# A change to a kernel

A Trainium2 kernel in raw Bass. Each change is traced through the code before it is run; then its result is given, and at the end why.

## The inputs

From the reference program:

~~~python
kernel_name = 'mk_cond_resid_d4_seqx_r8_59fc8a'
~~~

The reference program's inputs, by name, type and shape:

~~~text
x: float32 [2, 512, 128]
cond_8: float32 [2, 8]
L0_cond_W_base: float32 [128, 128]
L0_cond_b_base: float32 [128]
L0_cond_As: float32 [8, 16, 128]
L0_cond_Bs: float32 [8, 128, 16]
L1_cond_skill_gate: float32 [8, 128, 512]
L1_cond_skill_up: float32 [8, 128, 512]
L1_cond_skill_down: float32 [8, 512, 128]
L1_cond_shared_gate: float32 [128, 512]
L1_cond_shared_up: float32 [128, 512]
L1_cond_shared_down: float32 [512, 128]
L2_cond_weight: float32 [8, 128, 128]
L2_cond_mask: float32 [128, 128]
L2_cond_bias: float32 [128]
L3_cond_weight: float32 [8, 128, 128]
L3_cond_mask: float32 [128, 128]
L3_cond_bias: float32 [128]
~~~

## The kernel

This version passes the check below.

~~~python
from contextlib import ExitStack
import concourse.bass as bass
from concourse import mybir
ALU = mybir.AluOpType
ACT = mybir.ActivationFunctionType
AX_X = mybir.AxisListType.X
F32 = mybir.dt.float32
F32R = mybir.dt.float32r
BF16 = mybir.dt.bfloat16
U32 = mybir.dt.uint32
P = 128
LORA_SCALING = 32.0 / 16
def cond_resid_kernel(
    nc: bass.Bass,
    x: bass.AP,
    cond: bass.AP,
    w_base: bass.AP,
    b_base: bass.AP,
    lora_a: bass.AP,
    lora_b: bass.AP,
    skill_gate: bass.AP,
    skill_up: bass.AP,
    skill_down: bass.AP,
    shared_gate: bass.AP,
    shared_up: bass.AP,
    shared_down: bass.AP,
    w_l2: bass.AP,
    mask_l2: bass.AP,
    bias_l2: bass.AP,
    w_l3: bass.AP,
    mask_l3: bass.AP,
    bias_l3: bass.AP,
    out: bass.AP,
):
    B, T, D = x.shape
    E = cond.shape[1]
    R = lora_a.shape[1]
    I = skill_gate.shape[2]
    assert D == P and E * R == P and T == 4 * P and B == 2
    NT = T // P
    NC = I // P
    UNITS = [(b, k) for b in range(B) for k in range(3)]
    STEPS = len(UNITS) * NC
    HALF = STEPS // B
    GATES = 2
    UPS = 3
    GELUS = 3
    H_SLOTS = 4
    LAG = 2
    NSETS = 1 + 2 * B
    BL = 2
    Q = P // BL
    SQ = 32
    QD = P // SQ
    def weight_set(b, k):
        return 0 if k == 0 else 2 * b + k
    ctx = ExitStack()
    with ctx:
        def sb(name, shape, dt=F32):
            return ctx.enter_context(nc.sbuf_tensor(name, shape, dt))
        def sem(name):
            return ctx.enter_context(nc.semaphore(name))
        ident = sb("ident", [P, P])
        tiny = sb("tiny", [P, 2])
        x_nat = sb("x_nat", [P, B, NT, D])
        xT = sb("xT", [P, T])
        xT_hi = sb("xT_hi", [P, T], F32R)
        xT_lo = sb("xT_lo", [P, T], F32R)
        a_sb = sb("a_sb", [P, D])
        b_nat = sb("b_nat", [Q, E, BL * R])
        wbase_sb = sb("wbase_sb", [P, D])
        b_lr = sb("b_lr", [Q, BL, E, R])
        bT = sb("bT", [P, P])
        a_w = sb("a_w", [P, B, D])
        own_group = sb("own_group", [P, 1, E])
        cond_own = sb("cond_own", [P, B, E])
        cond_col = sb("cond_col", [P, B])
        lora_scale = sb("lora_scale", [P, B])
        w0_eff = sb("w0_eff", [P, B, P])
        w0_hi = sb("w0_hi", [P, P], F32R)
        w0_lo = sb("w0_lo", [P, P], F32R)
        bias0_row = sb("bias0_row", [1, P])
        bias0 = sb("bias0", [P, 1])
        cond_row = sb("cond_row", [P, B, E])
        top_val = sb("top_val", [P, B, 8])
        top_idx = sb("top_idx", [P, B, 8], U32)
        top_dif = sb("top_dif", [P, B, 1])
        top_tanh = sb("top_tanh", [P, B, 1])
        route_w = sb("route_w", [P, B, 2])
        x1 = sb("x1", [P, B, T])
        x1_hi = sb("x1_hi", [P, B, T], F32R)
        x1_lo = sb("x1_lo", [P, B, T], F32R)
        w_raw = sb("w_raw", [P, NSETS, 3, I])
        w_hi = sb("w_hi", [P, NSETS, 3, I], F32R)
        w_lo = sb("w_lo", [P, NSETS, 3, I], F32R)
        gelu_g = sb("gelu_g", [P, GELUS, T])
        h_last = sb("h_last", [P, T])
        h_hi = sb("h_hi", [P, H_SLOTS, T], F32R)
        h_lo = sb("h_lo", [P, H_SLOTS, T], F32R)
        gw = sb("gw", [P, 2, E, P])
        mask_nat = sb("mask_nat", [P, 2, 1, P])
        wmask = sb("wmask", [P, 2, B, P])
        wres = sb("wres", [P, B, P])
        a3_turned = sb("a3_turned", [P, B, P])
        a3T = sb("a3T", [P, B, P])
        w23 = sb("w23", [P, B, P])
        bias2_col = sb("bias2_col", [P, 1])
        bias3_row = sb("bias3_row", [P, 1, P])
        bias2_terms = sb("bias2_terms", [P, B, P])
        terms_hi = sb("terms_hi", [P, B, P], F32R)
        terms_lo = sb("terms_lo", [P, B, P], F32R)
        ones_r = sb("ones_r", [P, P], F32R)
        bias23 = sb("bias23", [P, B, P])
        x2_part = sb("x2_part", [P, T])
        x2T = sb("x2T", [P, B, T])
        out_raw = sb("out_raw", [P, NT // 2, D])
        out_sb = sb("out_sb", [P, B, NT, D])
        ones_bf16 = nc.const_aps.tensor(1.0, (P, T), BF16)
        def bank(name):
            return ctx.enter_context(nc.psum_tensor(name, [P, T], F32))
        gate_ps = [bank(f"gate_ps{i}") for i in range(GATES)]
        up_ps = [bank(f"up_ps{i}") for i in range(UPS)]
        acc_ps = [bank(f"acc_ps{b}") for b in range(B)]
        misc_ps = bank("misc_ps")
        busy_ps = acc_ps[1]
        bT_ps = misc_ps
        xT_ps = [[gate_ps[0], gate_ps[1]], [acc_ps[1], acc_ps[1]]]
        w0_ps = [up_ps[0], misc_ps]
        x1_ps = [[up_ps[2], acc_ps[0]], [acc_ps[1]]]
        bias0_ps = acc_ps[0][:, T // 2:T // 2 + 1]
        wsum_ps = misc_ps[:].rearrange("p (l b t) -> p l b t", l=2, b=B)
        fold_ps = misc_ps
        last_ps = [gate_ps[0], up_ps[0]]
        out_ps = [[acc_ps[0], misc_ps], [gate_ps[1], up_ps[1]]]
        x_in = [sem(f"x_in{b}") for b in range(B)]
        condrow_in = sem("condrow_in")
        lora_a_in = sem("lora_a_in")
        lora_b_in = sem("lora_b_in")
        wbase_in = sem("wbase_in")
        bias0_in = sem("bias0_in")
        bias0_ps_ready = sem("bias0_ps_ready")
        bias0_ready = sem("bias0_ready")
        w_in = [[sem(f"w_in{s}_{m}") for m in range(3)] for s in range(NSETS)]
        gw_in = sem("gw_in")
        mask_in = sem("mask_in")
        bias2_in = sem("bias2_in")
        bias3_in = sem("bias3_in")
        out_done = sem("out_done")
        tiny_ready = sem("tiny_ready")
        ident_ready = sem("ident_ready")
        xT_ps_ready = sem("xT_ps_ready")
        xT_ready = sem("xT_ready")
        b_lr_ready = sem("b_lr_ready")
        bT_ps_ready = sem("bT_ps_ready")
        bT_ready = sem("bT_ready")
        select_step = sem("select_step")
        a_w0_ready = sem("a_w0_ready")
        a_w1_ready = sem("a_w1_ready")
        w0_ps_ready = sem("w0_ps_ready")
        w0_ready = sem("w0_ready")
        xT_hi_ready = sem("xT_hi_ready")
        xT_lo_ready = sem("xT_lo_ready")
        w0_hi_ready = sem("w0_hi_ready")
        w0_lo_ready = sem("w0_lo_ready")
        x1_ps_ready = sem("x1_ps_ready")
        x1_hi_ready = sem("x1_hi_ready")
        x1_lo_ready = sem("x1_lo_ready")
        x1_ready = sem("x1_ready")
        topk_step = sem("topk_step")
        top_tanh_ready = sem("top_tanh_ready")
        route_step = sem("route_step")
        w_hi_ready = sem("w_hi_ready")
        w_lo_ready = sem("w_lo_ready")
        gate_ready = sem("gate_ready")
        up_ready = sem("up_ready")
        gelu_done = sem("gelu_done")
        h_ready = sem("h_ready")
        h_hi_ready = sem("h_hi_ready")
        h_lo_ready = sem("h_lo_ready")
        down_done = sem("down_done")
        wsum_step = sem("wsum_step")
        wmask_ready = sem("wmask_ready")
        wres_ready = sem("wres_ready")
        a3_turned_ready = sem("a3_turned_ready")
        a3_ready = sem("a3_ready")
        w23_ps_ready = sem("w23_ps_ready")
        w23_ready = sem("w23_ready")
        ones_r_ready = sem("ones_r_ready")
        terms_ready = sem("terms_ready")
        terms_hi_ready = sem("terms_hi_ready")
        terms_lo_ready = sem("terms_lo_ready")
        bias23_ready = sem("bias23_ready")
        x2_part_ready = sem("x2_part_ready")
        last_down_done = sem("last_down_done")
        x2_ready = sem("x2_ready")
        out_ps_ready = sem("out_ps_ready")
        out_ready = sem("out_ready")
        out_raw_ready = sem("out_raw_ready")
        out00_ready = sem("out00_ready")
        act_out_done = sem("act_out_done")
        SPLIT_AT = {1 + 3 * n + m: (ws, m) for n, ws in enumerate(range(1, NSETS)) for m in range(3)}
        ROW1_IN, ROW1_SPLIT, ROW1_AT = 2, 3, 7
        SUMS_AT = {s: 2 if s in (10, 12, 14, 16) else 1 for s in range(6, 18)}
        MASK_AT, TURN_AT, FOLD_AT, X2_AT, W23_AT, OUT0_AT = 18, 19, 20, 21, 22, 23
        LAST = STEPS - 1
        SUMMED = LAST - 3
        def x1_columns(b, half):
            n = T // len(x1_ps[b])
            return slice(half * n, (half + 1) * n)
        def x1_halves(b):
            return sum(len(x1_ps[r]) for r in range(b + 1))
        TAIL_ORDER = (1, 0)
        HALVES = [slice(0, T // 2), slice(T // 2, T)]
        BUSY_AT_START = 35 * P
        block = ctx.enter_context(nc.Block())
        @block.sync
        def _(sp):
            x_v = x.rearrange("b (p n) d -> b p n d", n=NT)
            sp.dma_start(b_nat[:], lora_b.rearrange("e (q l) r -> q e (l r)", l=BL)).then_inc(lora_b_in, 16)
            sp.dma_start(x_nat[:, 0], x_v[0]).then_inc(x_in[0], 16)
            sp.dma_start(w_raw[:, 0, 2].rearrange("p (c d) -> p c d", c=NC),
                         shared_down.rearrange("(c p) d -> p c d", p=P)).then_inc(w_in[0][2], 16)
            sp.dma_start(x_nat[:, 1], x_v[1]).then_inc(x_in[1], 16)
            def fetch_experts(b):
                for k in range(2):
                    e = sp.value_load(top_idx[0:1, b, k:k + 1], min_val=0, max_val=E - 1)
                    s = weight_set(b, k + 1)
                    sp.dma_start(w_raw[:, s, 0], skill_gate[bass.ds(e, 1)].rearrange("a h i -> (a h) i")) \
                        .then_inc(w_in[s][0], 16)
                    sp.dma_start(w_raw[:, s, 1], skill_up[bass.ds(e, 1)].rearrange("a h i -> (a h) i")) \
                        .then_inc(w_in[s][1], 16)
                    sp.dma_start(w_raw[:, s, 2].rearrange("p (c d) -> p c d", c=NC),
                                 skill_down[bass.ds(e, 1)].rearrange("a (c p) d -> p (a c) d", p=P)) \
                        .then_inc(w_in[s][2], 16)
            sp.wait_ge(topk_step, 2 * B + 1)
            fetch_experts(0)
            sp.dma_start(mask_nat[:, 0, 0], mask_l2).then_inc(mask_in, 16)
            sp.dma_start(gw[:, 0], w_l2.rearrange("g o t -> o g t")).then_inc(gw_in, 16)
            w3_q = w_l3.rearrange("g (i a) (j b) -> j a (g i) b", i=QD, j=QD)
            mask3_q = mask_l3.rearrange("(i a) (j b) -> j a i b", i=QD, j=QD)
            for j in range(QD):
                sp.dma_start(gw[j * SQ:(j + 1) * SQ, 1].rearrange("a g (i b) -> a (g i) b", i=QD), w3_q[j]) \
                    .then_inc(gw_in, 16)
            sp.dma_start(bias2_col[:], bias_l2.rearrange("(p a) -> p a", a=1)).then_inc(bias2_in, 16)
            sp.dma_start(bias3_row[:, 0], bias_l3.partition_broadcast(P)).then_inc(bias3_in, 16)
            fetch_experts(1)
            for j in range(QD):
                sp.dma_start(mask_nat[j * SQ:(j + 1) * SQ, 1, 0].rearrange("a (i b) -> a i b", i=QD), mask3_q[j]) \
                    .then_inc(mask_in, 16)
            out_v = out.rearrange("b (p n) d -> b p n d", n=NT)
            first, second = slice(0, NT // 2), slice(NT // 2, NT)
            sp.wait_ge(out00_ready, 1)
            sp.dma_start(out_v[0][:, first], out_sb[:, 0, first]).then_inc(out_done, 16)
            sp.wait_ge(out_ready, 2)
            sp.dma_start(out_v[1][:, second], out_sb[:, 1, second]).then_inc(out_done, 16)
            sp.wait_ge(out_done, 2 * 16)
        @block.gpsimd
        def _(pool):
            nc.gpsimd.memset(tiny[:], 0.0).then_inc(tiny_ready, 1)
            nc.gpsimd.memset(ident[:], 0.0).then_inc(ident_ready, 1)
            pool.wait_ge(ident_ready, 1)
            nc.gpsimd.affine_select(out=ident[:], in_=ident[:], compare_op=ALU.not_equal, fill=1.0, base=0,
                                    pattern=[[-1, P]], channel_multiplier=1).then_inc(ident_ready, 1)
            pool.dma_start(w_raw[:, 0, 0], shared_gate).then_inc(w_in[0][0], 16)
            pool.dma_start(w_raw[:, 0, 1], shared_up).then_inc(w_in[0][1], 16)
            def split_lo(ws, m):
                pool.wait_ge(w_hi_ready, 3 * ws + m + 1)
                nc.gpsimd.tensor_tensor(w_lo[:, ws, m], w_raw[:, ws, m], w_hi[:, ws, m].bitcast(F32),
                                        ALU.subtract).then_inc(w_lo_ready, 1)
            def x1_whole(b):
                pool.wait_ge(x1_hi_ready, x1_halves(b))
                pool.wait_ge(x1_lo_ready, x1_halves(b))
                nc.gpsimd.tensor_tensor(x1[:, b], x1_hi[:, b].bitcast(F32), x1_lo[:, b].bitcast(F32), ALU.add) \
                    .then_inc(x1_ready, 1)
            pool.wait_ge(lora_a_in, 16)
            pool.wait_ge(select_step, 4)
            nc.gpsimd.tensor_tensor(a_w[:, 1], a_sb[:], lora_scale[:, 1:2].to_broadcast([P, D]), ALU.mult) \
                .then_inc(a_w1_ready, 1)
            for m in range(3):
                split_lo(0, m)
            for s in range(STEPS):
                if s in SPLIT_AT:
                    split_lo(*SPLIT_AT[s])
                if s == ROW1_SPLIT + 1:
                    pool.wait_ge(w0_ready, 2)
                    pool.wait_ge(w0_hi_ready, 1)
                    nc.gpsimd.tensor_tensor(w0_lo[:], w0_eff[:, 1], w0_hi[:].bitcast(F32), ALU.subtract) \
                        .then_inc(w0_lo_ready, 1)
                if s == ROW1_AT:
                    x1_whole(0)
                if s == HALF + 1:
                    x1_whole(1)
                if s == MASK_AT:
                    pool.wait_ge(wmask_ready, 1)
                    pool.wait_ge(ident_ready, 2)
                    nc.gpsimd.tensor_tensor(wres[:], wmask[:, 0],
                                            ident[:].rearrange("p (a t) -> p a t", a=1).to_broadcast([P, B, P]),
                                            ALU.add).then_inc(wres_ready, 1)
                if s == FOLD_AT:
                    nc.gpsimd.memset(ones_r[:].bitcast(F32), 1.0).then_inc(ones_r_ready, 1)
                    pool.wait_ge(a3_ready, 1)
                    pool.wait_ge(bias2_in, 16)
                    nc.gpsimd.tensor_scalar(bias2_terms[:], a3T[:], bias2_col[:, 0:1], None, ALU.mult) \
                        .then_inc(terms_ready, 1)
                    pool.wait_ge(terms_ready, 1)
                    nc.gpsimd.tensor_copy(terms_hi[:], bias2_terms[:]).then_inc(terms_hi_ready, 1)
                    pool.wait_ge(terms_hi_ready, 1)
                    nc.gpsimd.tensor_tensor(terms_lo[:], bias2_terms[:], terms_hi[:].bitcast(F32), ALU.subtract) \
                        .then_inc(terms_lo_ready, 1)
            pool.wait_ge(bias23_ready, 1)
            pool.wait_ge(out_raw_ready, 1)
            nc.gpsimd.tensor_tensor(out_sb[:, 0, 0:NT // 2], out_raw[:], bias23[:, 0:1].to_broadcast([P, NT // 2, P]),
                                    ALU.add).then_inc(out00_ready, 1)
        @block.scalar
        def _(act):
            act.dma_start(cond_row[:].rearrange("p b e -> p (b e)"),
                          cond.rearrange("b e -> (b e)").partition_broadcast(P)).then_inc(condrow_in, 16)
            act.dma_start(a_sb[:], lora_a.rearrange("e r c -> (e r) c")).then_inc(lora_a_in, 16)
            act.dma_start(wbase_sb[:], w_base).then_inc(wbase_in, 16)
            act.dma_start(bias0_row[:], b_base.rearrange("(a p) -> a p", a=1)).then_inc(bias0_in, 16)
            act.wait_ge(tiny_ready, 1)
            nc.scalar.activation(tiny[:, 1:2], tiny[:, 0:1], ACT.Gelu_apprx_tanh)
            act.wait_ge(lora_a_in, 16)
            act.wait_ge(select_step, 4)
            nc.scalar.activation(a_w[:, 0], a_sb[:], ACT.Copy, scale=lora_scale[:, 0:1]).then_inc(a_w0_ready, 1)
            for half in range(2):
                ts = slice(half * T // 2, (half + 1) * T // 2)
                act.wait_ge(xT_ps_ready, half + 1)
                nc.scalar.activation(xT[:, ts], xT_ps[0][half][:, ts], ACT.Copy).then_inc(xT_ready, 1)
            def w_split(s, m):
                act.wait_ge(w_in[s][m], 16)
                nc.scalar.activation(w_hi[:, s, m], w_raw[:, s, m], ACT.Copy).then_inc(w_hi_ready, 1)
            def x1_upper(b):
                act.wait_ge(bias0_ready, 1)
                for half, bank in enumerate(x1_ps[b]):
                    ts = x1_columns(b, half)
                    act.wait_ge(x1_ps_ready, 2 * b + half + 1)
                    nc.scalar.activation(x1_hi[:, b, ts], bank[:, 0:ts.stop - ts.start], ACT.Identity,
                                         bias=bias0[:, 0:1]).then_inc(x1_hi_ready, 1)
            act.wait_ge(bias0_ps_ready, 1)
            nc.scalar.activation(bias0[:], bias0_ps, ACT.Copy).then_inc(bias0_ready, 1)
            x1_upper(0)
            act.wait_ge(topk_step, B + 1)
            nc.scalar.activation(top_tanh[:], top_dif[:], ACT.Tanh, scale=0.5).then_inc(top_tanh_ready, 1)
            act.wait_ge(w_hi_ready, 2)
            w_split(0, 2)
            def h_upper(s):
                if s >= H_SLOTS:
                    act.wait_ge(down_done, s - H_SLOTS + 1)
                act.wait_ge(h_ready, s + 1)
                nc.scalar.activation(h_hi[:, s % H_SLOTS], up_ps[s % UPS][:], ACT.Copy).then_inc(h_hi_ready, 1)
            for s in range(STEPS):
                act.wait_ge(gate_ready, s + 1)
                if s >= GELUS:
                    act.wait_ge(h_ready, s - GELUS + 1)
                nc.scalar.activation(gelu_g[:, s % GELUS], gate_ps[s % GATES][:], ACT.Gelu_apprx_tanh) \
                    .then_inc(gelu_done, 1)
                if s >= 1:
                    h_upper(s - 1)
                if s in SPLIT_AT:
                    w_split(*SPLIT_AT[s])
                if s == ROW1_SPLIT:
                    act.wait_ge(xT_ps_ready, 3)
                    nc.scalar.activation(xT_hi[:], xT_ps[1][0][:], ACT.Copy).then_inc(xT_hi_ready, 1)
                if s == ROW1_SPLIT + 1:
                    act.wait_ge(w0_ready, 2)
                    nc.scalar.activation(w0_hi[:], w0_eff[:, 1], ACT.Copy).then_inc(w0_hi_ready, 1)
                if s == ROW1_AT + 1:
                    x1_upper(1)
            act.wait_ge(out_ps_ready, 1)
            nc.scalar.activation(out_raw[:].rearrange("p n o -> p (n o)"), out_ps[0][0][:, 0:T // 2], ACT.Copy) \
                .then_inc(out_raw_ready, 1)
            out_v = out.rearrange("b (p n) d -> b p n d", n=NT)
            first, second = slice(0, NT // 2), slice(NT // 2, NT)
            act.wait_ge(out_ready, 1)
            act.dma_start(out_v[0][:, second], out_sb[:, 0, second]).then_inc(act_out_done, 16)
            act.wait_ge(out_ready, 3)
            act.dma_start(out_v[1][:, first], out_sb[:, 1, first]).then_inc(act_out_done, 16)
            act.wait_ge(act_out_done, 2 * 16)
        @block.vector
        def _(dve):
            dve.wait_ge(ident_ready, 2)
            nc.vector.reduce_sum(own_group[:], ident[:].rearrange("p (a g o) -> p a g o", a=1, o=R), AX_X) \
                .then_inc(select_step, 1)
            dve.wait_ge(condrow_in, 16)
            dve.wait_ge(select_step, 1)
            nc.vector.tensor_tensor(cond_own[:], cond_row[:], own_group[:].to_broadcast([P, B, E]), ALU.mult) \
                .then_inc(select_step, 1)
            for b in range(B):
                nc.vector.max(top_val[:, b], cond_row[:, b]).then_inc(topk_step, 1)
            dve.wait_ge(select_step, 2)
            nc.vector.reduce_sum(cond_col[:], cond_own[:], AX_X).then_inc(select_step, 1)
            dve.wait_ge(topk_step, B)
            nc.vector.tensor_tensor(top_dif[:], top_val[:, :, 1:2], top_val[:, :, 0:1], ALU.subtract) \
                .then_inc(topk_step, 1)
            dve.wait_ge(select_step, 3)
            nc.vector.tensor_scalar(lora_scale[:], cond_col[:], LORA_SCALING, None, ALU.mult).then_inc(select_step, 1)
            dve.wait_ge(lora_b_in, 16)
            nc.vector.tensor_copy(b_lr[:], b_nat[:].rearrange("q e (l r) -> q l e r", l=BL)).then_inc(b_lr_ready, 1)
            for b in range(B):
                nc.vector.max_index(top_idx[:, b], top_val[:, b], cond_row[:, b]).then_inc(topk_step, 1)
            dve.wait_ge(bT_ps_ready, 1)
            nc.vector.tensor_copy(bT[:].rearrange("p (q l) -> p l q", l=BL),
                                  bT_ps[:, 0:P].rearrange("p (l q) -> p l q", l=BL)).then_inc(bT_ready, 1)
            def layer0_weight(b):
                dve.wait_ge(w0_ps_ready, b + 1)
                nc.vector.tensor_tensor(w0_eff[:, b], w0_ps[b][:, 0:P], ident[:], ALU.add).then_inc(w0_ready, 1)
            layer0_weight(0)
            def w_upper(m):
                dve.wait_ge(w_in[0][m], 16)
                nc.vector.tensor_copy(w_hi[:, 0, m], w_raw[:, 0, m]).then_inc(w_hi_ready, 1)
            def x1_lower(b, half):
                ts = x1_columns(b, half)
                dve.wait_ge(bias0_ready, 1)
                dve.wait_ge(x1_hi_ready, 2 * b + half + 1)
                nc.vector.scalar_tensor_tensor(x1_lo[:, b, ts], x1_ps[b][half][:, 0:ts.stop - ts.start], bias0[:, 0:1],
                                               x1_hi[:, b, ts].bitcast(F32), ALU.add, ALU.subtract) \
                    .then_inc(x1_lo_ready, 1)
            w_upper(0)
            x1_lower(0, 0)
            w_upper(1)
            x1_lower(0, 1)
            def routing_weights():
                dve.wait_ge(top_tanh_ready, 1)
                for k, sign in enumerate((-0.5, 0.5)):
                    nc.vector.tensor_scalar(route_w[:, :, k:k + 1], top_tanh[:], sign, 0.5, ALU.mult, ALU.add) \
                        .then_inc(route_step, 1)
            assert sum(SUMS_AT.values()) == B * E
            def group_sums(first, count):
                for n in range(first, first + count):
                    g, b = n // B, n % B
                    scalar = cond_row[:, b, g:g + 1]
                    dve.wait_ge(gw_in, (1 + QD) * 16)
                    if g == 0:
                        dve.wait_ge(w0_ready, 2)
                        nc.vector.tensor_scalar(wsum_ps[:, :, b], gw[:, :, g], scalar, None, ALU.mult) \
                            .then_inc(wsum_step, 1)
                    else:
                        dve.wait_ge(wsum_step, n - B + 1)
                        nc.vector.scalar_tensor_tensor(wsum_ps[:, :, b], gw[:, :, g], scalar, wsum_ps[:, :, b],
                                                       ALU.mult, ALU.add).then_inc(wsum_step, 1)
            def h_product(s):
                b, k = UNITS[s // NC]
                up = up_ps[s % UPS]
                dve.wait_ge(up_ready, s + 1)
                dve.wait_ge(gelu_done, s + 1)
                if k == 1:
                    dve.wait_ge(route_step, 2)
                if s == LAST:
                    for half in TAIL_ORDER:
                        ts = HALVES[half]
                        nc.vector.scalar_tensor_tensor(h_last[:, ts], up[:, ts], route_w[:, b, k - 1:k],
                                                       gelu_g[:, s % GELUS, ts], ALU.mult, ALU.mult).then_inc(h_ready, 1)
                        if half == TAIL_ORDER[0]:
                            h_lower(s - 1)
                elif k == 0:
                    nc.vector.tensor_tensor(up[:], up[:], gelu_g[:, s % GELUS], ALU.mult).then_inc(h_ready, 1)
                else:
                    nc.vector.scalar_tensor_tensor(up[:], up[:], route_w[:, b, k - 1:k], gelu_g[:, s % GELUS],
                                                   ALU.mult, ALU.mult).then_inc(h_ready, 1)
            def h_lower(s):
                if s >= H_SLOTS:
                    dve.wait_ge(down_done, s - H_SLOTS + 1)
                dve.wait_ge(h_ready, s + 1)
                dve.wait_ge(h_hi_ready, s + 1)
                nc.vector.tensor_tensor(h_lo[:, s % H_SLOTS], up_ps[s % UPS][:],
                                        h_hi[:, s % H_SLOTS].bitcast(F32), ALU.subtract).then_inc(h_lo_ready, 1)
            def output(b, half):
                m = NT // 2
                dve.wait_ge(out_ps_ready, 2 if b == 0 else 3 + TAIL_ORDER.index(half))
                nc.vector.tensor_tensor(out_sb[:, b, half * m:(half + 1) * m],
                                        out_ps[b][half][:, 0:m * P].rearrange("p (n o) -> p n o", n=m),
                                        bias23[:, b:b + 1].to_broadcast([P, m, P]), ALU.add).then_inc(out_ready, 1)
            routing_weights()
            for s in range(STEPS):
                h_product(s)
                if 1 <= s < LAST:
                    h_lower(s - 1)
                if s in SUMS_AT:
                    group_sums(sum(n for t, n in SUMS_AT.items() if t < s), SUMS_AT[s])
                if s == ROW1_SPLIT:
                    layer0_weight(1)
                if s == ROW1_SPLIT + 1:
                    dve.wait_ge(xT_ps_ready, 3)
                    dve.wait_ge(xT_hi_ready, 1)
                    nc.vector.tensor_tensor(xT_lo[:], xT_ps[1][0][:], xT_hi[:].bitcast(F32), ALU.subtract) \
                        .then_inc(xT_lo_ready, 1)
                if s == ROW1_AT + 1:
                    x1_lower(1, 0)
                if s == X2_AT:
                    dve.wait_ge(down_done, HALF)
                    dve.wait_ge(x1_ready, 1)
                    nc.vector.tensor_tensor(x2T[:, 0], acc_ps[0][:], x1[:, 0], ALU.add).then_inc(x2_ready, 1)
                if s == MASK_AT:
                    dve.wait_ge(mask_in, (1 + QD) * 16)
                    dve.wait_ge(wsum_step, B * E)
                    nc.vector.tensor_tensor(wmask[:], wsum_ps, mask_nat[:].to_broadcast([P, 2, B, P]), ALU.mult) \
                        .then_inc(wmask_ready, 1)
                if s == TURN_AT:
                    dve.wait_ge(wmask_ready, 1)
                    nc.vector.transpose(a3_turned[:].rearrange("p b o -> p (b o)"),
                                        wmask[:, 1].rearrange("p b t -> p (b t)")).then_inc(a3_turned_ready, 1)
                if s == FOLD_AT:
                    dve.wait_ge(a3_turned_ready, 1)
                    nc.vector.tensor_tensor(a3T[:], a3_turned[:],
                                            ident[:].rearrange("p (a t) -> p a t", a=1).to_broadcast([P, B, P]),
                                            ALU.add).then_inc(a3_ready, 1)
                if s == W23_AT:
                    dve.wait_ge(w23_ps_ready, 1)
                    nc.vector.tensor_copy(w23[:].rearrange("p b o -> p (b o)"), fold_ps[:, B * P:2 * B * P]) \
                        .then_inc(w23_ready, 1)
                    dve.wait_ge(bias3_in, 16)
                    nc.vector.tensor_tensor(bias23[:], fold_ps[:, 0:B * P].rearrange("p (b o) -> p b o", b=B),
                                            bias3_row[:].to_broadcast([P, B, P]), ALU.add).then_inc(bias23_ready, 1)
                if s == LAST - 1:
                    dve.wait_ge(down_done, SUMMED + 1)
                    dve.wait_ge(x1_ready, 2)
                    nc.vector.tensor_tensor(x2_part[:], acc_ps[1][:], x1[:, 1], ALU.add).then_inc(x2_part_ready, 1)
            dve.wait_ge(x2_part_ready, 1)
            for n, half in enumerate(TAIL_ORDER):
                ts = HALVES[half]
                dve.wait_ge(last_down_done, n + 1)
                nc.vector.tensor_tensor(x2T[:, 1, ts], last_ps[half][:, 0:T // 2], x2_part[:, ts], ALU.add) \
                    .then_inc(x2_ready, 1)
            dve.wait_ge(bias23_ready, 1)
            output(0, 1)
            for half in TAIL_ORDER:
                output(1, half)
        @block.tensor
        def _(pe):
            mm = nc.tensor.matmul
            def keep_busy(columns):
                for first in range(0, columns, T):
                    n = min(T, columns - first)
                    mm(busy_ps[:, 0:n], ones_bf16[:, 0:P], ones_bf16[:, 0:n], start=True, stop=True)
            def transpose_x(b, ns):
                pe.wait_ge(x_in[b], 16)
                for n in ns:
                    last = nc.tensor.transpose(xT_ps[b][2 * n // NT][:, n * P:(n + 1) * P], x_nat[:, b, n], ident[:])
                last.then_inc(xT_ps_ready, 1)
            def layer0_base(b):
                pe.wait_ge(wbase_in, 16)
                mm(w0_ps[b][:, 0:P], wbase_sb[:], ident[:], start=True, stop=False)
            def layer0_lora(b):
                pe.wait_ge(bT_ready, 1)
                pe.wait_ge((a_w0_ready, a_w1_ready)[b], 1)
                mm(w0_ps[b][:, 0:P], a_w[:, b], bT[:], start=False, stop=True).then_inc(w0_ps_ready, 1)
            def layer0_row0():
                pe.wait_ge(w0_ready, 1)
                for half, bank in enumerate(x1_ps[0]):
                    ts = x1_columns(0, half)
                    pe.wait_ge(xT_ready, half + 1)
                    if half == 1:
                        pe.wait_ge(bias0_ready, 1)
                    mm(bank[:, 0:ts.stop - ts.start], w0_eff[:, 0], xT[:, ts], start=True, stop=True) \
                        .then_inc(x1_ps_ready, 1)
            def layer0_row1():
                bank = x1_ps[1][0]
                pe.wait_ge(xT_hi_ready, 1)
                pe.wait_ge(w0_hi_ready, 1)
                pe.wait_ge(w0_lo_ready, 1)
                pe.wait_ge(xT_lo_ready, 1)
                mm(bank[:], w0_hi[:], xT_hi[:], start=True, stop=False)
                mm(bank[:], w0_lo[:], xT_hi[:], start=False, stop=False)
                mm(bank[:], w0_hi[:], xT_lo[:], start=False, stop=True).then_inc(x1_ps_ready, 1)
            keep_busy(BUSY_AT_START)
            pe.wait_ge(ident_ready, 2)
            pe.wait_ge(b_lr_ready, 1)
            for l in range(BL):
                last = nc.tensor.transpose(bT_ps[:, l * Q:(l + 1) * Q], b_lr[:, l].rearrange("q e r -> q (e r)"),
                                           ident[0:Q, 0:Q])
            last.then_inc(bT_ps_ready, 1)
            layer0_base(0)
            transpose_x(0, range(0, NT // 2))
            layer0_lora(0)
            transpose_x(0, range(NT // 2, NT))
            layer0_base(1)
            pe.wait_ge(bias0_in, 16)
            mm(bias0_ps, bias0_row[:], ident[0:1, 0:1], start=True, stop=True).then_inc(bias0_ps_ready, 1)
            layer0_row0()
            layer0_lora(1)
            HI_HI, HI_LO, LO_HI = range(3)
            def product(s, m, part, start, stop):
                b, k = UNITS[s // NC]
                ws, c = weight_set(b, k), s % NC
                cols = slice(c * P, (c + 1) * P)
                ps = (gate_ps[s % GATES], up_ps[s % UPS])[m]
                if start:
                    if m == 0 and s >= GATES:
                        pe.wait_ge(gelu_done, s - GATES + 1)
                    if m == 1 and s >= UPS:
                        pe.wait_ge(h_lo_ready, s - UPS + 1)
                if part == HI_HI:
                    pe.wait_ge(w_hi_ready, 3 * ws + m + 1)
                    pe.wait_ge(x1_hi_ready, x1_halves(b))
                    last = mm(ps[:], w_hi[:, ws, m, cols], x1_hi[:, b], start=start, stop=stop)
                elif part == HI_LO:
                    pe.wait_ge(w_lo_ready, 3 * ws + m + 1)
                    last = mm(ps[:], w_lo[:, ws, m, cols], x1_hi[:, b], start=start, stop=stop)
                else:
                    pe.wait_ge(x1_lo_ready, x1_halves(b))
                    last = mm(ps[:], w_hi[:, ws, m, cols], x1_lo[:, b], start=start, stop=stop)
                if stop:
                    last.then_inc((gate_ready, up_ready)[m], 1)
            def down(s):
                b, k = UNITS[s // NC]
                ws, c, i = weight_set(b, k), s % NC, s % H_SLOTS
                cols = slice(c * P, (c + 1) * P)
                pe.wait_ge(w_lo_ready, 3 * ws + 3)
                pe.wait_ge(h_hi_ready, s + 1)
                mm(acc_ps[b][:], w_hi[:, ws, 2, cols], h_hi[:, i], start=s % HALF == 0, stop=False)
                mm(acc_ps[b][:], w_lo[:, ws, 2, cols], h_hi[:, i], start=False, stop=False)
                pe.wait_ge(h_lo_ready, s + 1)
                mm(acc_ps[b][:], w_hi[:, ws, 2, cols], h_lo[:, i], start=False, stop=s in (HALF - 1, SUMMED)) \
                    .then_inc(down_done, 1)
            def down_apart(s):
                b, k = UNITS[s // NC]
                ws, c, i = weight_set(b, k), s % NC, s % H_SLOTS
                cols = slice(c * P, (c + 1) * P)
                pe.wait_ge(w_lo_ready, 3 * ws + 3)
                pe.wait_ge(h_hi_ready, s + 1)
                if s == SUMMED + 1:
                    pe.wait_ge(gelu_done, STEPS - 1)
                    pe.wait_ge(h_lo_ready, s + 1)
                for half in TAIL_ORDER:
                    mm(last_ps[half][:, 0:T // 2], w_hi[:, ws, 2, cols], h_hi[:, i, HALVES[half]],
                       start=s == SUMMED + 1, stop=False)
                for half in TAIL_ORDER:
                    mm(last_ps[half][:, 0:T // 2], w_lo[:, ws, 2, cols], h_hi[:, i, HALVES[half]], start=False, stop=False)
                pe.wait_ge(h_lo_ready, s + 1)
                for half in TAIL_ORDER:
                    last = mm(last_ps[half][:, 0:T // 2], w_hi[:, ws, 2, cols], h_lo[:, i, HALVES[half]],
                              start=False, stop=False)
                last.then_inc(down_done, 1)
            def down_last():
                b, k = UNITS[LAST // NC]
                ws, c = weight_set(b, k), LAST % NC
                pe.wait_ge(w_in[ws][2], 16)
                for n, half in enumerate(TAIL_ORDER):
                    pe.wait_ge(h_ready, LAST + n + 1)
                    mm(last_ps[half][:, 0:T // 2], w_raw[:, ws, 2, c * P:(c + 1) * P], h_last[:, HALVES[half]],
                       start=False, stop=True).then_inc(last_down_done, 1)
            def output(b, half):
                if b == 1:
                    pe.wait_ge(gelu_done, STEPS)
                    pe.wait_ge(h_lo_ready, STEPS - 1)
                    pe.wait_ge(x2_ready, 2 + TAIL_ORDER.index(half))
                for j in range(NT // 2):
                    n = half * NT // 2 + j
                    last = mm(out_ps[b][half][:, j * P:(j + 1) * P], x2T[:, b, n * P:(n + 1) * P], w23[:, b],
                              start=True, stop=True)
                last.then_inc(out_ps_ready, 1)
            def gate_half(half, part, start):
                ts = x1_columns(0, half)
                for s in range(GATES):
                    mm(gate_ps[s][:, ts], w_hi[:, 0, 0, s * P:(s + 1) * P], part[:, 0, ts], start=start, stop=False)
            pe.wait_ge(w_hi_ready, 1)
            for half in range(2):
                pe.wait_ge(x1_hi_ready, half + 1)
                gate_half(half, x1_hi, half == 0)
            pe.wait_ge(x1_lo_ready, 1)
            gate_half(0, x1_lo, False)
            for s in range(GATES):
                product(s, 1, HI_HI, True, False)
            pe.wait_ge(x1_lo_ready, 2)
            gate_half(1, x1_lo, False)
            for s in range(GATES):
                product(s, 0, HI_LO, False, True)
            for s in range(GATES):
                product(s, 1, LO_HI, False, False)
            for s in range(GATES):
                product(s, 1, HI_LO, False, True)
            for s in range(GATES, STEPS + LAG):
                if s < STEPS:
                    for m in range(2):
                        product(s, m, HI_HI, True, False)
                        product(s, m, HI_LO, False, False)
                        product(s, m, LO_HI, False, True)
                if s == ROW1_IN:
                    transpose_x(1, range(NT))
                if s == ROW1_AT:
                    layer0_row1()
                if s == W23_AT:
                    pe.wait_ge(wres_ready, 1)
                    pe.wait_ge(a3_ready, 1)
                    for b in range(B):
                        mm(fold_ps[:, (B + b) * P:(B + b + 1) * P], wres[:, b], a3T[:, b], start=True, stop=True)
                    pe.wait_ge(ones_r_ready, 1)
                    pe.wait_ge(terms_hi_ready, 1)
                    mm(fold_ps[:, 0:B * P], ones_r[:], terms_hi[:].rearrange("p b t -> p (b t)"), start=True, stop=False)
                    pe.wait_ge(terms_lo_ready, 1)
                    mm(fold_ps[:, 0:B * P], ones_r[:], terms_lo[:].rearrange("p b t -> p (b t)"), start=False, stop=True) \
                        .then_inc(w23_ps_ready, 1)
                if s == OUT0_AT:
                    pe.wait_ge(x2_ready, 1)
                    pe.wait_ge(w23_ready, 1)
                    output(0, 0)
                if s - LAG == LAST:
                    down_last()
                    pe.wait_ge(bias23_ready, 1)
                    output(0, 1)
                elif s - LAG > SUMMED:
                    down_apart(s - LAG)
                else:
                    down(s - LAG)
            for half in TAIL_ORDER:
                output(1, half)
_INS = ["x", "cond_8", "L0_cond_W_base", "L0_cond_b_base", "L0_cond_As", "L0_cond_Bs",
        "L1_cond_skill_gate", "L1_cond_skill_up", "L1_cond_skill_down",
        "L1_cond_shared_gate", "L1_cond_shared_up", "L1_cond_shared_down",
        "L2_cond_weight", "L2_cond_mask", "L2_cond_bias", "L3_cond_weight", "L3_cond_mask", "L3_cond_bias"]
def kernel(**inputs):
    import numpy as np
    import concourse.bacc as bacc
    from concourse.bass_utils import run_bass_kernel_spmd
    nc = bacc.Bacc("TRN2", target_bir_lowering=False, num_devices=1)
    arrays, args = {}, []
    for name in _INS:
        a = np.ascontiguousarray(inputs[name])
        arrays[f"in_{name}"] = a
        args.append(nc.dram_tensor(f"in_{name}", a.shape, mybir.dt.from_np(a.dtype), kind="ExternalInput").ap())
    args.append(nc.dram_tensor("out", inputs["x"].shape, F32, kind="ExternalOutput").ap())
    cond_resid_kernel(nc, *args)
    r = run_bass_kernel_spmd(nc, [arrays], core_ids=[0])
    return r.results[0]["out"]
~~~

## The check

Each version is built for the chip and then run in the instruction-level simulator with its race detector on. The run must end, and the outputs must be finite and agree with the reference within bounds. A version can fail by a data race, a semaphore race, a deadlock, NaN or inf, wrong values, a read of memory that it has not written, or a refusal by the build. The simulator fills memory that was never written with NaN and refuses most reads of bytes that still belong to an earlier tile. The race detector takes semaphore waits and drains, with what follows from them, as order. Queue order serves between TensorE's matmuls and transposes, except in the row-tile case below; on another engine it does not order a compute instruction's write after an earlier compute instruction's read, whatever the distance. It also counts as data races, when nothing orders them, two engines on one PSUM bank and 32-partition quadrant, reads included; two matmuls from different row tiles of one tiling mode into one bank and quadrant; and two Pool instructions in which different Q7 cores both read or both write the same 16 partitions, the cores being counted from each operand's start partition. A wait on an engine's compute instruction covers its earlier compute instructions. Most reads of SBUF or PSUM bytes last written under another tensor's name are refused, padding included.

## Change 1, to the kernel above

~~~diff
--- before.py
+++ after.py
@@ -251,9 +251,11 @@
             first, second = slice(0, NT // 2), slice(NT // 2, NT)
             sp.wait_ge(out00_ready, 1)
             sp.dma_start(out_v[0][:, first], out_sb[:, 0, first]).then_inc(out_done, 16)
-            sp.wait_ge(out_ready, 2)
+            sp.wait_ge(out_ready, 3)
             sp.dma_start(out_v[1][:, second], out_sb[:, 1, second]).then_inc(out_done, 16)
-            sp.wait_ge(out_done, 2 * 16)
+            sp.wait_ge(out_ready, 5)
+            sp.dma_start(out_v[1][:, 1], out_sb[:, 1, 1]).then_inc(out_done, 16)
+            sp.wait_ge(out_done, 3 * 16)
         @block.gpsimd
         def _(pool):
             nc.gpsimd.memset(tiny[:], 0.0).then_inc(tiny_ready, 1)
@@ -371,11 +373,11 @@
             nc.scalar.activation(out_raw[:].rearrange("p n o -> p (n o)"), out_ps[0][0][:, 0:T // 2], ACT.Copy) \
                 .then_inc(out_raw_ready, 1)
             out_v = out.rearrange("b (p n) d -> b p n d", n=NT)
-            first, second = slice(0, NT // 2), slice(NT // 2, NT)
+            second = slice(NT // 2, NT)
             act.wait_ge(out_ready, 1)
             act.dma_start(out_v[0][:, second], out_sb[:, 0, second]).then_inc(act_out_done, 16)
-            act.wait_ge(out_ready, 3)
-            act.dma_start(out_v[1][:, first], out_sb[:, 1, first]).then_inc(act_out_done, 16)
+            act.wait_ge(out_ready, 4)
+            act.dma_start(out_v[1][:, 0], out_sb[:, 1, 0]).then_inc(act_out_done, 16)
             act.wait_ge(act_out_done, 2 * 16)
         @block.vector
         def _(dve):
@@ -465,12 +467,16 @@
                 dve.wait_ge(h_hi_ready, s + 1)
                 nc.vector.tensor_tensor(h_lo[:, s % H_SLOTS], up_ps[s % UPS][:],
                                         h_hi[:, s % H_SLOTS].bitcast(F32), ALU.subtract).then_inc(h_lo_ready, 1)
-            def output(b, half):
+            def output_row0(half):
                 m = NT // 2
-                dve.wait_ge(out_ps_ready, 2 if b == 0 else 3 + TAIL_ORDER.index(half))
-                nc.vector.tensor_tensor(out_sb[:, b, half * m:(half + 1) * m],
-                                        out_ps[b][half][:, 0:m * P].rearrange("p (n o) -> p n o", n=m),
-                                        bias23[:, b:b + 1].to_broadcast([P, m, P]), ALU.add).then_inc(out_ready, 1)
+                dve.wait_ge(out_ps_ready, 2)
+                nc.vector.tensor_tensor(out_sb[:, 0, half * m:(half + 1) * m],
+                                        out_ps[0][half][:, 0:m * P].rearrange("p (n o) -> p n o", n=m),
+                                        bias23[:, 0:1].to_broadcast([P, m, P]), ALU.add).then_inc(out_ready, 1)
+            def output_row1(half, j):
+                dve.wait_ge(out_ps_ready, 3 + TAIL_ORDER.index(half) * (NT // 2) + j)
+                nc.vector.tensor_tensor(out_sb[:, 1, half * NT // 2 + j], out_ps[1][half][:, j * P:(j + 1) * P],
+                                        bias23[:, 1], ALU.add).then_inc(out_ready, 1)
             routing_weights()
             for s in range(STEPS):
                 h_product(s)
@@ -523,9 +529,10 @@
                 nc.vector.tensor_tensor(x2T[:, 1, ts], last_ps[half][:, 0:T // 2], x2_part[:, ts], ALU.add) \
                     .then_inc(x2_ready, 1)
             dve.wait_ge(bias23_ready, 1)
-            output(0, 1)
+            output_row0(1)
             for half in TAIL_ORDER:
-                output(1, half)
+                for j in range(NT // 2):
+                    output_row1(half, j)
         @block.tensor
         def _(pe):
             mm = nc.tensor.matmul
@@ -649,7 +656,8 @@
                     n = half * NT // 2 + j
                     last = mm(out_ps[b][half][:, j * P:(j + 1) * P], x2T[:, b, n * P:(n + 1) * P], w23[:, b],
                               start=True, stop=True)
-                last.then_inc(out_ps_ready, 1)
+                    if b == 1 or j == NT // 2 - 1:
+                        last.then_inc(out_ps_ready, 1)
             def gate_half(half, part, start):
                 ts = x1_columns(0, half)
                 for s in range(GATES):
~~~

### Trace

1. The hunks in order.
   - Sync: the store of row 1, tiles 2:4, now waits `out_ready` 3 instead of 2. A new store of tile 1 waits `out_ready` 5. The final wait on `out_done` goes from 32 to 48.
   - Scalar: the name `first` is gone. The row 1 store now waits `out_ready` 4 and moves only tile 0.
   - Vector, definitions: `output` is split into `output_row0(half)`, which adds two tiles, and `output_row1(half, j)`, which adds one [128,128] tile and waits `out_ps_ready` at `3 + index * 2 + j`.
   - Vector, tail: `output_row0(1)` is followed by four `output_row1` calls.
   - Tensor: `output` increments `out_ps_ready` after every row 1 matmul, and only after the last matmul for row 0. The banks touched are `out_ps[1] = [gate_ps[1], up_ps[1]]`.

2. Does the count of `out_ps_ready` still match its waits? With NT = 4, NT // 2 = 2.
   - At `s == OUT0_AT`, `output(0, 0)` increments only at j = 1, giving 1.
   - `output(0, 1)` gives 2.
   - The loop `for half in TAIL_ORDER` with (1, 0) runs `output(1, 1)`: j = 0 gives 3 and j = 1 gives 4. `output(1, 0)` then gives 5 and 6.
   - On Vector, `output_row0(1)` waits 2. `output_row1(1,0)` waits 3 + 0 + 0 = 3, (1,1) waits 4, (0,0) waits 3 + 2 + 0 = 5, and (0,1) waits 6.
   - Scalar waits 1 before it copies `out_ps[0][0]`.
   Each row 1 wait names the matmul that wrote its own 128 columns, all increments come from TensorE in program order, and no wait lacks its increment.

3. Does `out_ready` match the stores? `output_row0(1)` gives 1, row 1 tile 2 gives 2, tile 3 gives 3, tile 0 gives 4, and tile 1 gives 5.
   - Scalar waits 1 and stores row 0 tiles 2:4, then waits 4 and stores `out_sb[:, 1, 0]`.
   - Sync waits 3 for tiles 2:4 and 5 for tile 1.
   Every store follows the Vector write it reads, and row 0 tiles 0:2 still wait on `out00_ready`. The stored DRAM slices are disjoint: row 0 second half, row 0 first half, row 1 tiles 2 and 3, tile 0, tile 1.

4. `out_done` now receives three increments of 16, and its only wait is 48, their full sum. The Trainium skill's page on DMA warns that intermediate values on a shared semaphore do not say which transfer landed. No intermediate value is waited on here, so that hazard has nothing to act on. `act_out_done` has two stores and waits 32.

5. Operand shapes. `out_sb[:, 1, half * NT // 2 + j]` is [128,128]: half 1 gives 2 + j, half 0 gives j. `out_ps[1][half][:, j * P:(j + 1) * P]` is [128,128] fp32, and `bias23[:, 1]` is [128,128] in SBUF. There is one PSUM input and one SBUF input, with an SBUF output, which VectorE may do. `bias23` is fully written before `bias23_ready`, which is waited just ahead. In the scalar block `first` has no remaining use, and in the sync block it is still defined.

6. What does Vector read while TensorE goes on writing? The tile on the TensorE side, for `output(1, 1)`, runs:
   - waits `gelu_done` STEPS, `h_lo_ready` STEPS - 1, and `x2_ready` 2 + 0;
   - j = 0: matmul into `up_ps[1][:, 0:128]`, `out_ps_ready` becomes 3;
   - j = 1: matmul into `up_ps[1][:, 128:256]`, `out_ps_ready` becomes 4.
   No wait stands between the two matmuls. On Vector, `output_row1(1, 0)` does `dve.wait_ge(out_ps_ready, 3)` and then reads `up_ps[1][:, 0:128]`. `bank(name)` allocates [P, 512] fp32, which is 2048 bytes per partition: one whole bank. Columns 0:128 and 128:256 are therefore in one bank, and both accesses cover all 128 partitions, so all four quadrants.

7. Is the j = 1 matmul ordered before that read by something else? Before the read, Vector has waited on `last_down_done` 2, `bias23_ready`, `out_ps_ready` 2 and `out_ps_ready` 3. The latest TensorE instruction covered by any of these is the j = 0 matmul. A wait on a matmul covers earlier TensorE work, while the j = 1 matmul is later. Vector's first wait that covers it is `out_ps_ready` 4, in the next call, after the read has been issued.

8. Is it ordered after the read instead? That would need TensorE to wait on an increment that follows the Vector read, namely `out_ready` 2. TensorE never waits on `out_ready`. The matmul's latest waits, such as `x2_ready` 2, come from Vector work before that read. So the pair is unordered in both directions.

9. Could timing hide it? Between `x2_ready` 2 and the read, Vector still has the half 0 sum and `output_row0(1)` to do, so the j = 1 matmul may well have finished. That is elapsed time; the detector counts as order only waits, drains and what follows from them. The Trainium skill's PSUM page states that TensorE writing and VectorE reading one bank and quadrant at once collide even at disjoint columns, and asks for a guard by bank and quadrant. The old code met this by incrementing once, after the second matmul.

10. The second pair repeats the pattern. `output(1, 0)` writes `gate_ps[1]` columns 0:128 (count 5) and 128:256 (count 6). `output_row1(0, 0)` waits 5 and reads columns 0:128. Nothing orders it with the last matmul. Row 0 is unaffected, since both `output(0, ·)` calls increment only after their second matmul.

11. Does `start=True` at j = 1 damage tile j = 0? It clears written bits over the bank, not data, and the j = 0 group was already complete with `stop=True`. The values stand.

12. Counts, shapes and stores hold, and neither a deadlock nor wrong arithmetic follows from them. What remains is the PSUM bank conflict in step 6, first on `up_ps[1]` and again on `gate_ps[1]`. It is unordered by every printed wait, so it should be reported whatever the simulated timing. The forecast is a data race.

Verdict before the run: it fails with a data race (chance of passing: 4 in 100).

### Result

The version failed with a data race.

~~~text
PsumBankConflict: PSUM bank conflict (core 0): DVE READ(up_ps1) and the earlier PE WRITE(up_ps1) both use PSUM bank 3, partitions 0-31, and nothing orders them: the earlier instruction is PE instruction #264 and engine DVE is only synchronized with PE instructions through #263.
Prior Instruction I-1303 :  PE Matmult out=[dt.float32@up_ps1_set+128:[[512, 128], [1, 128]]] in=[dt.float32@w23_set+128:[[256, 128], [1, 128]], dt.float32@x2T_set+896:[[1024, 128], [1, 128]]] start_tensor_calc=True stop_tensor_calc=True tile_size=(128, 128) tile_position=(0, 0)  update:S[out_ps_ready]++1
Current Instruction I-692 : DVE TensorTensor wait:S[out_ps_ready]>=3 out=[dt.float32@out_sb_set+768:[[1024, 128], [1, 128]]] in=[dt.float32@up_ps1_set:[[512, 128], [1, 128]], dt.float32@bias23_set+128:[[256, 128], [1, 128]]] op=AluOpType.add  update:S[out_ready]++1
~~~

## Trying a fix

Steps 6 to 8 found this: I-692 is `output_row1(1, 0)` waiting `out_ps_ready` 3, and PE #264 (I-1303, `up_ps1_set+128`) is the j = 1 matmul, one past the covered #263. Step 10 names the `gate_ps[1]` twin; the same wait line governs both.

~~~diff
--- before.py
+++ after.py
@@ -475,5 +475,5 @@
                                         bias23[:, 0:1].to_broadcast([P, m, P]), ALU.add).then_inc(out_ready, 1)
             def output_row1(half, j):
-                dve.wait_ge(out_ps_ready, 3 + TAIL_ORDER.index(half) * (NT // 2) + j)
+                dve.wait_ge(out_ps_ready, 2 + (TAIL_ORDER.index(half) + 1) * (NT // 2))
                 nc.vector.tensor_tensor(out_sb[:, 1, half * NT // 2 + j], out_ps[1][half][:, j * P:(j + 1) * P],
                                         bias23[:, 1], ALU.add).then_inc(out_ready, 1)
~~~

Both adds of half 1 now wait for 4 and both of half 0 for 6, so the two matmuls of a bank precede any Vector read of it. TensorE reaches 6 without waiting on `out_ready`, so no cycle arises. The adds of row 1 stay per tile and the stores stay as in the change, and `out_ready` still ends at 5. Writes to `gate_ps[1]` during reads of `up_ps[1]` use another bank. The remaining risk is a fault hidden in the new stores, whose slices are disjoint. Chance of passing: 95 in 100.

The patched version passed the check.

The pass, not run on a chip, confirms that no unordered pair is left on `up_ps[1]` or `gate_ps[1]`. The patch cures the fault and keeps the adds of row 1 per tile and the stores of the change. It gives up the overlap of a half's first add with its second matmul, so nothing waits for the increments to 3 and 5. Dropping those and renumbering the waits would mend it on the TensorE side.

## Why change 1 failed

Two engines on one PSUM bank and quadrant need an order even at disjoint columns, by the check and the Trainium skill's PSUM page. The single increment after both matmuls supplied it before.

On a chip (not run) a real overlap would raise `PSUM_COLLISION` and mostly return wrong data to the reader, by that page. Vector's intervening adds may hide it, but nothing guarantees that.

The trace in hindsight. Steps 6 to 8 decided it, and step 9 was right that elapsed time is no order. The failing run stopped at the first pair and did not reach the pair on `gate_ps[1]` (step 10); the same code makes that one unordered, and the patched wait of 6 orders it. The failing run did not test the counts of steps 2 to 4. The patched version keeps them on the increment side, with `out_ps_ready` reaching 6, `out_ready` 5 and `out_done` 48, and it passed with the stores of the change.

To carry over. When one completion increment after several matmuls is split into one per matmul, check whether the reader released early shares a PSUM bank and quadrant with a later matmul that does not wait for that reader; disjoint columns do not separate them.
